# A change to a kernel

A Trainium2 kernel in raw Bass. Each change is traced through the code before it is run; then its result is given, and at the end why.

## The inputs

From the reference program:

~~~python
kernel_name = 'mk_prb_d1_jaxref_r2_d10c29'
_drawn_inputs = setup_inputs
def setup_inputs(seed: int=0):
    np.random.seed(seed)
    _w = jnp.asarray
    def _L0_attn_setup():
        import jax, jax.numpy as jnp
        import numpy as np
        B, S, D, H = (4, 1024, 512, 16)
        HD = D // H
        key = jax.random.key(seed)
        ks = jax.random.split(key, 5)
        s = 1.0 / np.sqrt(D)
        return {'x': jax.random.normal(ks[0], (B, S, D), dtype=jnp.float32), 'W_attn': jax.random.normal(ks[1], (D, 3 * D), dtype=jnp.float32) * s, 'b_attn': jnp.zeros((3 * D,), dtype=jnp.float32), 'W_proj': jax.random.normal(ks[2], (D, D), dtype=jnp.float32) * s, 'b_proj': jnp.zeros((D,), dtype=jnp.float32)}
    _L0_attn_in = _L0_attn_setup()
    def _L0_ffn_setup():
        import jax, jax.numpy as jnp
        import numpy as np
        BLOCK = 16
        _GRID = jnp.array([0.0, 0.5, 1.0, 1.5, 2.0, 3.0, 4.0, 6.0], dtype=jnp.float32)
        _MID = jnp.array([0.25, 0.75, 1.25, 1.75, 2.5, 3.5, 5.0], dtype=jnp.float32)
        def fp4_quant_dequant(x):
            shape = x.shape
            xb = x.reshape(shape[:-1] + (shape[-1] // BLOCK, BLOCK))
            scale = jnp.max(jnp.abs(xb), axis=-1, keepdims=True) / 6.0
            scale = jnp.maximum(scale, jnp.float32(1e-12))
            xn = xb / scale
            idx = jnp.searchsorted(_MID, jnp.abs(xn))
            q = _GRID[idx] * jnp.sign(xn) * scale
            return q.reshape(shape)
        def fp4_linear(x, w):
            xq = fp4_quant_dequant(x)
            wq = fp4_quant_dequant(w)
            return jnp.einsum('bsk,nk->bsn', xq, wq)
        key = jax.random.key(seed)
        k1, k2, k3, k4 = jax.random.split(key, 4)
        H, I = (512, 1408)
        x = jax.random.normal(k1, (4, 2048, H), dtype=jnp.float32)
        w_gate = jax.random.normal(k2, (I, H), dtype=jnp.float32) * 0.02
        w_up = jax.random.normal(k3, (I, H), dtype=jnp.float32) * 0.02
        w_down = jax.random.normal(k4, (H, I), dtype=jnp.float32) * 0.02
        return {'x': x, 'w_gate': w_gate, 'w_up': w_up, 'w_down': w_down}
    _L0_ffn_in = _L0_ffn_setup()
    _d = {'L0_attn_x': _L0_attn_in['x'], 'L0_attn_W_attn': _L0_attn_in['W_attn'], 'L0_attn_b_attn': _L0_attn_in['b_attn'], 'L0_attn_W_proj': _L0_attn_in['W_proj'], 'L0_attn_b_proj': _L0_attn_in['b_proj'], 'L0_ffn_w_gate': _L0_ffn_in['w_gate'], 'L0_ffn_w_up': _L0_ffn_in['w_up'], 'L0_ffn_w_down': _L0_ffn_in['w_down']}
    _x0 = _d['L0_attn_x']
    _d['L0_attn_x'] = jax.random.normal(jax.random.fold_in(jax.random.key(seed), 1), (8, 1024, 512), dtype=_x0.dtype)
    del _x0
    return _d
def setup_inputs(seed=0):
    import zlib
    import numpy as np
    out = dict(_drawn_inputs(seed))
    spreads = {'L0_attn_b_attn': (0.0, 0.1), 'L0_attn_b_proj': (0.0, 0.1)}
    factors = {}
    for name, (base, spread) in spreads.items():
        noise = np.random.default_rng([zlib.crc32(name.encode()), seed]).standard_normal(out[name].shape)
        drawn = base * np.exp(spread * noise) if base else spread * noise
        out[name] = jnp.asarray(drawn.astype(out[name].dtype))
    for name, factor in factors.items():
        out[name] = (out[name] * factor).astype(out[name].dtype)
    return out
~~~

## The kernel

This version passes the check below. Parts that the changes do not touch are left out, as marked.

~~~python
from contextlib import ExitStack
import concourse.bass as bass
from concourse import mybir
P = 128
ALU = mybir.AluOpType
ACT = mybir.ActivationFunctionType
AX = mybir.AxisListType
F32 = mybir.dt.float32
F32R = mybir.dt.float32r
BF16 = mybir.dt.bfloat16
HEADS = 16
EPS = 1e-5
MASKED = -1e30
# ... lines 14 to 21 left out
    def after(self, name, shape, dt=F32):
# ... lines 23 to 32 left out
def attention(nc, ctx, banks, memory, shared, x, w_attn, b_attn, w_proj, b_proj, w_gate, w_up, w_down, qk_scratch, ones_scratch,
              inv_scratch, wp_scratch, acc, wq):
    B, S, D = x.shape
    HD = D // HEADS
    KC = D // P
    ST = S // P
    HG = P // HD
    G = HEADS // HG
    PAIRS = HEADS // 2
    HP = 2 * HD
    QC = 512
    NQ = S // QC
# ... lines 45 to 50 left out
    def parts_of(kt):
        first, parts = kt * P + DIAG, []
        while S - first >= QC - P:
            n = min(QC, S - first)
            parts += [(range(h, h + 1), first, n) for h in range(2)]
            first += n
        if first < S:
            parts.append((range(2), first, S - first))
        return [*parts, (range(2), kt * P, min(DIAG, S - kt * P))]
# ... lines 60 to 62 left out
    ST_RING, SLOTS, XR, RES = 3, 4, 4, 6
# ... lines 64 to 68 left out
    PT_COLS = 2 * P * sum(ST - k for k in range(RINGED - 1))
# ... lines 70 to 100 left out
    AHEAD = 2 * NQ
    QK = [(g, r, c) for c in range(NQ) for g in range(AHEAD // 2) for r in range(2)]
    QK += [(g, r, c) for g in range(AHEAD // 2, G) for r in range(2) for c in range(NQ)]
    GROUP0 = max(i for i, (g, _, _) in enumerate(QK) if g == 0) + 1
# ... lines 105 to 107 left out
    PROJ = [(use.rstrip("0123456789"), int(use.lstrip("TQKV"))) for use in PROJ]
    DENSE = [use for use in PROJ if use[0] != "T"] + [("P", k) for k in range(ST)]
    DN = {use: i for i, use in enumerate(DENSE)}
    ND = len(DENSE)
    assert NQ == 2 and XR == PER and AHEAD == ST - XR and len(QK) == NQK and len(PROJ) == NQK + ST + ST - XR
    assert ND % 2 == 0
    F = w_gate.shape[0]
    FC = F // P
# ... lines 116 to 118 left out
    LEFT = [(UP, FC - 1), *((DOWN, u) for u in range(B - 1, FC))]
    REST = [(0, FC - B + 1, GATE, B - 1), (FC - B + 1, B - 1, UP, B - 1)]
    assert UNITS == B * PER_BATCH + 1 and D == KC * P and PER_BATCH == 4 and len(LEFT) == PER_BATCH + 1
    NB = D // BLK
    sb = memory.after
    def sem(name):
        return ctx.enter_context(nc.semaphore(name))
    norm_stats = sb("norm_stats", [P, B * ST, 2])
    wa = sb("wa", [P, 2, KC, 3 * D], F32R)
    stack01 = sb("stack01", [P, 2, 4, S], F32R)
    left01 = memory.over("left01", [P, 2, 4, S], F32, "stack01")
    arena = sb("arena", [P, 2, KC, S], F32R)
    stage = sb("stage", [P, 2, 2, QC])
    v = sb("v", [P, ST, D])
    pt = sb("pt", [P, PT_COLS])
    mx = sb("mx", [P, P])
    mr = sb("mr", [TILES, 2, P], F32R)
    xs = sb("xs", [P, XR, D])
    yt = sb("yt", [P, G, S])
    yt_low = memory.over("yt_low", [P, G, S], F32R, "yt")
    wp = sb("wp", [P, KC, D])
    row_mask = memory.over("row_mask", [P, S], BF16, "wp")
    bqk = sb("bqk", [P, 2 * G])
    bvc = sb("bvc", [P, KC])
    bp = sb("bp", [P, D])
    st6 = sb("st6", [P, 2, 6])
    mv = sb("mv", [P, ST, 2])
    den = sb("den", [P, 2 * S // P])
    inv = sb("inv", [P, 2 * S // P])
    rob = sb("rob", [P, 4, D])
    ones = sb("ones", [P, HD])
    ident = sb("ident", [P, P])
    identb = sb("identb", [P, P], BF16)
    causal = sb("causal", [P, P], BF16)
    small = sb("small", [P, 3])
    eps, carrier, mhalf = (small[:, i:i + 1] for i in range(3))
    shared.xsc = sb("xsc", [P, 3, D // BLK])
    ps_s = banks.enter_context(nc.psum_tensor("ps_s", [P, S], F32))
    ps_st = banks.enter_context(nc.psum_tensor("ps_st", [P, ST_RING, 512], F32))
    ps_y = banks.enter_context(nc.psum_tensor("ps_y", [P, QC], F32))
# ... lines 159 to 168 stand in the diff
    bn_tile = sem("a_bn_tile")
    var_eps = sem("a_var_eps")
    rstd = sem("a_rstd")
    normed = sem("a_normed")
    kept = sem("a_kept")
    d_full = sem("a_d_full")
    t_full = sem("a_t_full")
    t_hi, t_lo = sem("a_t_hi"), sem("a_t_lo")
    qk_hi, qk_lo = sem("a_qk_hi"), sem("a_qk_lo")
    qk_out = [sem(f"a_qk_out{i}") for i in range(2)]
    v_done = sem("a_v_done")
    stack_in = [sem(f"a_stack_in{i}") for i in range(SLOTS)]
    s_full = sem("a_s_full")
    row_mask_in = sem("a_row_mask_in")
    row_zeroed = sem("a_row_zeroed")
    s_max = sem("a_s_max")
# ... lines 185 to 193 left out
    bias_cols, bias_full, bias_sum = sem("a_bias_cols"), sem("a_bias_full"), sem("a_bias_sum")
# ... lines 195 to 201 left out
    p_hi, p_lo, p_out, p_in = sem("a_p_hi"), sem("a_p_lo"), sem("a_p_out"), sem("a_p_in")
# ... lines 203 to 213 left out
    ONE = 1
    assert ST - RES == 2
    LOOPED = [*x_in, bn_part, bn_tile, var_eps, rstd, normed, kept, d_full, t_full, t_hi, t_lo, qk_hi, qk_lo, *qk_out,
              v_done, *stack_in, s_full, s_max, m_full, m_hi, m_lo, m_in, st_full, st_exp, pv_done, summed_up, first_sums, den_full,
              den_copy, den_in, inverted, last_inverted, inv_out, inv_in, y_div, y_hi, y_lo_first, y_lo_last, p_in, *res_in, o_res, o_sum, *o_out,
              *q_in, q_chain, q_t, q_abs, q_d, q_q, q_full, q_hi, q_lo, *q_out]
    DMA = 16
    LOADS = 7
    def res_tile(k, final):
        i = res_place(k, final)
        return res[:, i] if i < 2 else stage[:, :, :, :].rearrange("p a c n -> p (a c) n")[:, i - 2]
    def res_place(k, final):
        return k % 2 if final else k % RES
    def res_turn(b, k, final):
        if final:
# ... lines 229 to 236 stand in the diff
    SPLIT = G - 1
    def wp_halves(slot):
        return stack01[:, slot].rearrange("p a (c n) -> p (a c) n", n=D)[:, 0:2 * SPLIT]
    yt_high = stack01[:, 1, 0:SPLIT]
    assert G == 4 and D * 2 == S
    OUT_BANKS = 3
    def bank(kind, i):
        if kind == "P":
            return [ps_dense[:, 0], ps_dense[:, 1], ps_s[:, QC:S]][i % OUT_BANKS]
        return ps_dense[:, DN[kind, i] % 2]
    ob, res = rob[:, 0:2], rob[:, 2:4]
    dn = ob[:, 0]
    tail = rob[:, 1:4].rearrange("p a n -> p (a n)")
    def v_head(t, p, h):
        first = (2 * p + h) * HD
# ... lines 252 to 265 left out
    def exps(kt):
        cols = (ST - kt) * P
        a = pt[:, PT0[kt]:PT0[kt] + 2 * cols] if kt < RINGED else tail[:, TAIL0[kt]:TAIL0[kt] + 2 * cols]
# ... lines 269 to 274 left out
        first = (h + 2 * s) * HD
# ... lines 276 to 278 left out
    def scores_bank(p, n):
        if n % 2 == 0:
            return ps_s[:, :]
        return ps_st[:, ST_RING - 1] if p == 0 or (p == 1 and n < AHEAD_OF_ALL) else ps_dense[:, 0]
    def maxima_bank(p):
        return ps_s[:, 0:P] if p == 0 else ps_dense[:, 0, 0:P]
    def y_bank(p):
        return ps_dense[:, 1] if p % 2 == 0 else ps_y[:, :]
# ... lines 287 to 289 left out
    unit_space = [pt[:, i * 5 * D:(i + 1) * 5 * D].rearrange("p (a n) -> p a n", a=5) for i in range(2)]
    unit_scales = [pt[:, 10 * D + i * 3 * NB:10 * D + (i + 1) * 3 * NB].rearrange("p (a n) -> p a n", a=3) for i in range(2)]
# ... lines 292 to 297 left out
        matrix, first = rest
# ... lines 299 to 307 left out
    def beside_projection(final):
        return (3, 4) if final else (2, 3)
    def filled(eng, b, kind, i):
        eng.wait_ge(d_full, ONE + b * ND + DN[kind, i] + 1)
    def x_bank(t):
        return ps_st[:, t % ST_RING]
    TWOS = [("QK", 8, 0), ("QK", 8, 2), ("QK", 9, 1), ("QK", 10, 0), ("QK", 10, 2), ("QK", 11, 1), ("QK", 12, 0), ("QK", 12, 2)]
    BESIDE = {at: [(0, 2 * i), (0, 2 * i + 1)] for i, at in enumerate(TWOS)}
    BESIDE["QK", 14, 0] = "MAX"
    for i, at in enumerate([("QK", 14, 1), ("QK", 15, 1), ("V", 6, 1)]):
        BESIDE[at] = [(1, 2 * i), (1, 2 * i + 1)]
    assert len(TWOS) * 2 == TILES and AHEAD_OF_ALL >= EARLY + FLAT[:FLAT.index("S0")].count("T")
# ... lines 320 to 326 stand in the diff
        for b in range(B):
            body(b, b == B - 1)
    def rest_of(b):
        for first, end, matrix, unit in REST:
            if first <= b < end:
                return matrix, unit - first
    def batches_and_rest_in_line(body):
        for first, end, matrix, unit in REST:
            for b in range(first, end):
                body(b, False, (matrix, unit - first))
        body(B - 1, True, None)
    def batches_and_rest(eng, body):
        for first, end, matrix, unit in REST:
            with eng.Fori(first, end) as b:
                body(b, False, (matrix, unit - first))
        body(B - 1, True, None)
# ... lines 343 to 350 stand in the diff
            sp.sem_inc(s, ONE)
        sp.dma_start(bvc[:, :], b_attn[2 * D:3 * D].rearrange("(g p) -> p g", p=P),
                     allow_slow_non_contiguous=True).then_inc(b_load, DMA)
        sp.dma_start(bqk[:, :], b_attn[0:2 * D].rearrange("(g p) -> p g", p=P),
                     allow_slow_non_contiguous=True).then_inc(b_load, DMA)
        sp.dma_start(bp[:, :], b_proj.unsqueeze(0).to_broadcast([P, D])).then_inc(b_load, DMA)
# ... lines 357 to 363 stand in the diff
        def body(b, final, rest):
            for t in range(XR, ST):
                load_x(b, t)
            def load_unit(i):
                matrix, u = unit_of(b, rest, i)
                space = unit_space[i % 2][:, 0]
                if matrix == DOWN:
                    space = space.rearrange("p (r n) -> p r n", n=P)
                sp.dma_start(space, weights(matrix, u)).then_inc(q_in[i % 2], DMA)
            def store_unit(i):
                matrix, u = unit_of(b, rest, i)
                sp.wait_ge(q_lo, ONE + turn(b, i) + 1)
# ... lines 376 to 380 left out
            def stack_loads(p):
# ... lines 382 to 385 left out
                loads.append((stack(p)[KS:KM, 2:4], ones_scratch.unsqueeze(1).to_broadcast([2, 2, S])))
# ... lines 387 to 398 left out
            for i, (g, r, c) in enumerate(QK):
# ... lines 400 to 446 left out
            for p in range(PAIRS):
                if p == PAIRS - 1 and final:
                    sp.wait_ge(s_max, ONE + (b + 1) * PAIRS * TILES)
                    sp.dma_start(wp[:, 0], rows[:, 0]).then_inc(p_load, DMA)
# ... lines 451 to 460 left out
                if p == PAIRS - 3:
# ... lines 462 to 464 left out
                    else:
                        for t in range(XR):
                            load_x(b + 1, t)
                if p == PAIRS - 2 and not final:
                    sp.wait_ge(st_exp, ONE + b * PAIRS * NPARTS + (PAIRS - SLOTS + 1) * NPARTS)
                    for half in range(2):
                        sp.dma_start(wp_halves(0)[:, half * SPLIT:(half + 1) * SPLIT].bitcast(F32),
# ... lines 472 to 485 left out
        batches_and_rest(sp, body)
    def gpsimd(pool):
# ... lines 488 to 493 left out
        pool.memset(ones[:, :], 1.0).then_inc(consts, 1)
        pool.wait_ge(zeroed, 1)
        for m in (ident, identb):
            pool.affine_select(out=m[:, :], in_=m[:, :], compare_op=ALU.not_equal, fill=1.0,
                               base=0, pattern=[[-1, P]], channel_multiplier=1)
        pool.affine_select(out=causal[:, :], in_=causal[:, :], compare_op=ALU.is_ge, fill=MASKED,
                           base=0, pattern=[[-1, P]], channel_multiplier=1).then_inc(consts, 1)
        pool.wait_ge(consts, 2)
        def inv_std(b, t, n=1):
            pool.wait_ge(bn_tile, ONE + b * ST + t + n)
            var = mv[:, t:t + n, 1]
            nc.gpsimd.tensor_tensor(var, var, eps[:, :].to_broadcast([P, n]), ALU.add).then_inc(var_eps, n)
# ... lines 506 to 523 stand in the diff
            def x_and_bias(t):
                pool.wait_ge(res_in[res_place(t, final)], ONE + res_turn(b, t, final) * DMA)
                nc.gpsimd.tensor_tensor(res_tile(t, final), res_tile(t, final), bp[:, :], ALU.add).then_inc(o_res, 1)
            def sum_up(p, kt):
                pool.wait_ge(st_exp, ONE + b * PAIRS * NPARTS + p * NPARTS + PART0[kt + 1])
                if kt > 1:
                    pool.wait_ge(summed_up, ONE + b * SUMS + SUMS0[p] + kt - 1)
                both = both_sums(p, final)
                cols = slice(kt * P, S)
                if kt == 1:
                    nc.gpsimd.tensor_tensor(both[:, :, cols], exps(0)[:, :, cols], exps(1), ALU.add).then_inc(summed_up, 1)
                else:
                    nc.gpsimd.tensor_tensor(both[:, :, cols], both[:, :, cols], exps(kt), ALU.add).then_inc(summed_up, 1)
            for i in range(2):
                pool.wait_ge(qk_out[i], ONE + b * (NQK // 2) * DMA + (NQK // 2) * DMA)
            for p in range(PAIRS):
                if p == PAIRS - 1 and not final:
                    inv_std(b + 1, 0, XR)
                if summed_in(p, final) is not None:
                    pool.wait_ge(den_full, ONE + b * PAIRS + summed_in(p, final) + 1)
                for kt in SUM_ORDER[:summed(p) - 1]:
                    sum_up(p, kt)
                if p == PAIRS - 1 and not final:
                    low_of_y(SPLIT - 1)
            pool.wait_ge(bias_sum, 1)
            for t in range(ST):
                x_and_bias(t)
        batches(pool, body)
    def vector(dve):
        def stats(b, t):
            dve.wait_ge(x_in[t % XR], ONE + b * (ST // XR) * DMA + (t // XR + 1) * DMA)
            nc.vector.bn_stats(st6[:, t % 2], xs[:, t % XR]).then_inc(bn_part, 1)
            if t == 0:
                dve.wait_ge(kept, ONE + b)
            dve.wait_ge(bn_part, ONE + b * ST + t + 1)
            nc.vector.memset(carrier[:, :], 0.0)
            nc.vector.bn_aggr(mv[:, t], st6[:, t % 2]).then_inc(bn_tile, 1)
        def norm(b, t):
            dve.wait_ge(rstd, ONE + b * ST + t + 1)
            nc.vector.tensor_scalar(xs[:, t % XR], xs[:, t % XR], mv[:, t, 0:1], mv[:, t, 1:2],
                                    ALU.subtract, ALU.mult).then_inc(normed, 1)
        def low_of_x(b, t):
            dve.wait_ge(t_hi, ONE + b * ST + t + 1)
# ... lines 567 to 594 stand in the diff
                dve.wait_ge(s_full, ONE + b * PAIRS * TILES + p * TILES + n + 1)
                keys = (q + 1) * P
                row = scores_bank(p, n)[:, 0:keys]
                nc.vector.tensor_tensor_reduce(row, row, row_mask[:, S - keys:S], -1.0, LARGEST, ALU.add, ALU.min,
                                               mx[:, h * ST + q:h * ST + q + 1]).then_inc(s_max, 1)
            def split_max(p):
                dve.wait_ge(m_full, ONE + b * PAIRS + p + 1)
                dve.wait_ge(m_in, ONE + b * PAIRS * 2 * DMA + p * 2 * DMA)
                nc.vector.tensor_copy(mr[:, 0], maxima_bank(p)[0:TILES, :]).then_inc(m_hi, 1)
                dve.wait_ge(m_hi, ONE + b * PAIRS + p + 1)
                nc.vector.tensor_tensor(mr[:, 1], maxima_bank(p)[0:TILES, :], mr[:, 0].bitcast(F32),
                                        ALU.subtract).then_inc(m_lo, 1)
# ... lines 607 to 620 left out
            def divide(p, halves=(0, 1)):
# ... lines 622 to 627 left out
                for s in halves:
                    rows = slice(s * HP, (s + 1) * HP)
                    nc.vector.tensor_tensor(by_tile(yt[first:first + HP, p // 2])[:, s::2], by_tile(y_bank(p)[rows]),
                                            by_tile(ob[rows, 0]), ALU.mult).then_inc(y_div, 1)
            def low_of_y(g):
                dve.wait_ge(y_hi, ONE + b * SPLIT * 2 + (g + 1) * 2)
                nc.vector.tensor_tensor(yt_low[:, g], yt[:, g], yt_high[:, g].bitcast(F32), ALU.subtract).then_inc(y_lo_first, 1)
            def add(k):
# ... lines 636 to 641 left out
                nc.vector.tensor_tensor(ob[:, k % 2], bank("P", k), res_tile(k, final), ALU.add).then_inc(o_sum, 1)
            def low_of_qk(i):
                g, r, c = QK[i]
                dve.wait_ge(qk_hi, ONE + b * NQK + i + 1)
                nc.vector.scalar_tensor_tensor(out=stage[:, i % 2, 1].bitcast(F32R), in0=bank("QK", i),
                                               scalar=bqk[:, r * G + g:r * G + g + 1],
                                               in1=stage[:, i % 2, 0], op0=ALU.add,
                                               op1=ALU.subtract).then_inc(qk_lo, 1)
            def v_of(t):
                filled(dve, b, "V", t)
                nc.vector.tensor_copy(v[:, t], bank("V", t)).then_inc(v_done, 1)
# ... lines 653 to 668 left out
            def round_unit(i):
# ... lines 670 to 672 left out
                link(n, 5, nc.vector.scalar_tensor_tensor(out=d, in0=a, scalar=1.5 * ROUND, in1=t, op0=ALU.max, op1=ALU.add))
                nc.vector.scalar_tensor_tensor(out=d, in0=a, scalar=1.5 * ROUND, in1=d, op0=ALU.max,
                                               op1=ALU.subtract).then_inc(q_d, 1)
                dve.wait_ge(q_d, ONE + n + 1)
                nc.vector.tensor_tensor(in_blocks(t), in_blocks(d), wide(sc[:, 1]), ALU.mult).then_inc(q_q, 1)
            def low_of_unit(i):
# ... lines 679 to 681 left out
                nc.vector.tensor_tensor(unit_space[i % 2][:, 4].bitcast(F32R), ps_y[:, :], unit_space[i % 2][:, 3],
                                        ALU.subtract).then_inc(q_lo, 1)
# ... lines 684 to 686 left out
            aside = {("QK", 0): [(stats, b, 4)], ("QK", 1): [(norm, b, 4), (stats, b, 5)],
                     ("QK", 2): [(norm, b, 5), (stats, b, 6)], ("QK", 3): [(norm, b, 6), (stats, b, 7)],
                     ("V", 0): [(norm, b, 7), (keep,)]}
            for use in PROJ:
                kind, i = use
                for third in range(2):
                    if BESIDE.get((*use, third)) == "MAX":
                        split_max(0)
                    else:
                        for tile in BESIDE.get((*use, third), ()):
                            row_max(*tile)
                last = list(BESIDE.get((*use, 2), ()))
                if last:
                    row_max(*last.pop(0))
# ... lines 701 to 706 stand in the diff
                    scale_unit(0)
                if use == ("QK", 4):
                    round_unit(0)
                if use == ("QK", 5):
                    scale_unit(1)
                if use == ("V", 3):
                    round_unit(1)
                if use == ("V", 4):
                    low_of_unit(0)
                if use == ("V", 5):
                    low_of_unit(1)
                if final:
                    if use == ("QK", 7):
                        scale_unit(2)
                    if use == ("QK", 8):
                        round_unit(2)
                    if use == ("QK", 10):
                        low_of_unit(2)
            due = 0
            for p in range(PAIRS):
                for step in VECTOR_STEPS.split():
# ... lines 728 to 734 left out
                    elif step == "INV":
# ... lines 736 to 739 left out
                        if p == PAIRS - 1 and not final:
                            for g in range(1, SPLIT - 1):
                                low_of_y(g)
                            for t in range(XR):
# ... lines 744 to 746 left out
                    elif step == "MAX":
                        if p + 1 < PAIRS:
                            split_max(p + 1)
                        if p == PAIRS - 2 and not final:
                            for t in range(XR):
# ... lines 752 to 757 left out
            if not final:
                for t in range(XR - 1):
                    low_of_x(b + 1, t)
# ... lines 761 to 763 left out
            for k in range(ST):
                add(k)
                if k == 0 and not final:
                    low_of_x(b + 1, XR - 1)
                if k == 0:
                    scale_unit(one)
                if k == 1:
                    round_unit(one)
                if k == 2:
                    scale_unit(two)
                if k == 3:
                    round_unit(two)
                if k == 4:
                    low_of_unit(one)
# ... lines 778 to 792 stand in the diff
        def body(b, final, rest):
            def high_of_y(n):
                g, cols = n // 2, slice(n % 2 * QC, (n % 2 + 1) * QC)
                act.wait_ge(y_div, ONE + b * PAIRS * 2 + (g + 1) * 4)
                nc.scalar.activation(yt_high[:, g, cols], yt[:, g, cols], ACT.Copy).then_inc(y_hi, 1)
            def magnitudes(i):
                n = turn(b, i)
                act.wait_ge(q_t, ONE + n + 1)
                nc.scalar.activation(unit_space[i % 2][:, 2], unit_space[i % 2][:, 1], ACT.Abs, scale=ROUND).then_inc(q_abs, 1)
            def high_of_unit(i):
                n = turn(b, i)
                act.wait_ge(q_out[i % 2], ONE + slot_turns(b, i) * 2 * DMA)
                act.wait_ge(q_full, ONE + n + 1)
                nc.scalar.activation(unit_space[i % 2][:, 3].bitcast(F32R), ps_y[:, :], ACT.Copy).then_inc(q_hi, 1)
# ... lines 807 to 811 left out
            for kind, i in PROJ:
                if (kind, i) == ("QK", 4):
                    magnitudes(0)
                if (kind, i) == ("QK", 6):
# ... lines 816 to 818 left out
                if (kind, i) == ("QK", 5) and b == 0:
                    act.wait_ge(p_lo, 1)
                    for half in range(2):
                        act.dma_start(wp_scratch[half],
                                      wp_halves(1)[:, half * SPLIT:(half + 1) * SPLIT].bitcast(F32)).then_inc(p_out, DMA)
                if (kind, i) == ("QK", 8) and final:
                    magnitudes(2)
                if (kind, i) == ("QK", 10) and final:
# ... lines 827 to 829 left out
                if kind != "QK":
                    continue
                g, r, _ = QK[i]
                act.wait_ge(qk_out[i % 2], ONE + b * (NQK // 2) * DMA + (i // 2) * DMA)
                filled(act, b, "QK", i)
                nc.scalar.activation(stage[:, i % 2, 0].bitcast(F32R), bank("QK", i), ACT.Identity,
# ... lines 836 to 847 left out
            for p in range(PAIRS):
                for kt in range(ST):
# ... lines 850 to 856 left out
                    if kt == RINGED:
# ... lines 858 to 865 left out
                        nc.scalar.activation(both_sums(p, final)[:, :, 0:P], exps(0)[:, :, 0:P], ACT.Copy).then_inc(first_sums, 1)
                    for i, (heads, q, n) in enumerate(PARTS[kt]):
                        w = p * NPARTS + PART0[kt] + i
                        act.wait_ge(st_full, ONE + b * PAIRS * NPARTS + w + 1)
                        if len(heads) == 1:
                            nc.scalar.activation(exps(kt)[:, heads[0], q - kt * P:q - kt * P + n], ps_st[:, w % ST_RING, 0:n],
                                                 ACT.Exp, scale=SCALE).then_inc(st_exp, 1)
                        else:
                            nc.scalar.activation(exps(kt)[:, :, q - kt * P:q - kt * P + n],
                                                 ps_st[:, w % ST_RING, 0:2 * n].rearrange("p (h n) -> p h n", h=2),
                                                 ACT.Exp, scale=SCALE).then_inc(st_exp, 1)
                    if p == PAIRS - 2 and kt < (SPLIT - 1) * 2 and not final:
# ... lines 878 to 883 left out
            else:
                for n in range((SPLIT - 1) * 2, SPLIT * 2):
# ... lines 886 to 889 left out
            if not final:
                for t in range(XR):
# ... lines 892 to 908 left out
            high_of_unit(two)
            if final:
                store_unit(b, rest, two)
        batches_and_rest_in_line(body)
    def tensor(pe):
        pe.wait_ge(consts, 2)
        def transpose_x(b, t):
            pe.wait_ge(t_lo, ONE + b * ST + max(t - ST_RING + 1, 0))
            pe.wait_ge(normed, ONE + b * ST + t + 1)
            for k in range(KC):
                last = nc.tensor.transpose(x_bank(t)[:, k * P:(k + 1) * P], xs[:, t % XR, k * P:(k + 1) * P],
                                           ident[:, :])
# ... lines 921 to 931 stand in the diff
                if kind == "P" and i >= OUT_BANKS:
                    pe.wait_ge(o_sum, ONE + b * ST + i - OUT_BANKS + 1)
                    return
                if kind == "P" and i == OUT_BANKS - 1:
                    pe.wait_ge(s_max, ONE + (b + 1) * PAIRS * TILES)
                    return
                n = DN[kind, i] - 2
                if n < 0:
                    if b:
                        pe.wait_ge(o_sum, ONE + (b - 1) * ST + ST + n + 1)
                    return
                k, j = DENSE[n]
                s, per = {"QK": (qk_lo, NQK), "V": (v_done, ST)}[k]
                pe.wait_ge(s, ONE + b * per + j + 1)
            def beside(use, third):
                tiles = BESIDE.get((*use, third), ())
# ... lines 948 to 952 left out
            def split_product(use, left, right):
                terms = [(k, lh, rh) for k in range(KC) for lh, rh in ((0, 0), (0, 1), (1, 0))]
                for n, (k, lh, rh) in enumerate(terms):
                    if n in (len(terms) // 3, 2 * len(terms) // 3):
                        beside(use, n * 3 // len(terms) - 1)
                    last = nc.tensor.matmul(bank(*use), left(lh, k), right(rh, k), start=n == 0, stop=n == len(terms) - 1)
                last.then_inc(d_full, 1)
                beside(use, 2)
# ... lines 961 to 982 left out
            def transpose_unit(i):
# ... lines 984 to 986 left out
                for k in range(KC):
                    last = nc.tensor.transpose(ps_y[:, k * P:(k + 1) * P], unit_space[i % 2][:, 1, k * P:(k + 1) * P],
                                               ident[:, :])
                last.then_inc(q_full, 1)
            def transposed_scores(p, kt, i):
# ... lines 992 to 995 left out
                if w == ST_RING - 1:
                    pe.wait_ge(s_max, ONE + b * PAIRS * TILES + TILES + AHEAD_OF_ALL)
                pe.wait_ge(st_exp, ONE + b * PAIRS * NPARTS + max(w - ST_RING + 1, 0))
                diagonal = q == kt * P
                for j, h in enumerate(heads):
                    last = nc.tensor.matmul(ps_st[:, w % ST_RING, j * n:(j + 1) * n], stack(p)[0:KM, 2 + h, kt * P:(kt + 1) * P],
# ... lines 1002 to 1004 left out
            def mask_transposed(p, kt, i):
                heads, _, n = PARTS[kt][i]
                w = p * NPARTS + PART0[kt] + i
                if len(heads) == 1:
                    nc.tensor.matmul(ps_st[:, w % ST_RING, 0:P], causal[:, :], identb[:, :], start=False,
                                     stop=True).then_inc(st_full, 1)
                else:
                    nc.tensor.matmul(ps_st[:, w % ST_RING, 0:2 * n].rearrange("p (h n) -> p h n", h=2)[:, :, 0:P], causal[:, :],
# ... lines 1013 to 1034 left out
                                                start=True, stop=summed(p) >= ST - 1 + s)
                for kt in range(summed(p), ST):
                    for s in range(2):
                        if parity_tiles(kt, s) >= ST:
                            continue
                        for h in range(2):
                            last = nc.tensor.matmul(by_tile(den_bank(p)[y_rows(h, s), y_cols(kt, s)]), ones[:, :],
                                                    exps_of_parity(kt, h, s), start=False, stop=kt == ST - 2 + s)
                last.then_inc(den_full, 1)
            split = 0
            for use in PROJ:
                kind, i = use
                if kind == "T":
# ... lines 1048 to 1053 stand in the diff
                if kind == "QK":
                    g, r, c = QK[i]
                    split_product(use, lambda l, k: wa[:, l, k, r * D + g * P:r * D + (g + 1) * P],
                                  lambda l, k: arena[:, l, k, c * QC:(c + 1) * QC])
                else:
                    split_product(use, lambda l, k: arena[:, l, k, i * P:(i + 1) * P],
                                  lambda l, k: wa[:, l, k, 2 * D:3 * D])
                if use == ("V", 3):
                    transpose_unit(0)
                if use == ("V", 5):
                    transpose_unit(1)
                if use == ("QK", 9) and final:
                    transpose_unit(2)
            due = 0
            for p in range(PAIRS):
                for u in range(ST):
                    for step in STEPS[u].split():
                        if step[0] == "S":
# ... lines 1072 to 1093 left out
            if not final:
                for t in range(XR - 1):
# ... lines 1096 to 1098 left out
            def output(k, groups):
                rows = slice(OUT[k] * P, (OUT[k] + 1) * P)
                for g in groups:
                    terms = [(yt[:, g, rows], wp[:, g])]
                    if not final and g < SPLIT:
                        high, low = yt_high[:, g, rows], yt_low[:, g, rows]
                        terms = [(high, wp_halves(0)[:, g]), (high, wp_halves(0)[:, SPLIT + g]), (low, wp_halves(0)[:, g])]
                    for i, (left, right) in enumerate(terms):
                        last = nc.tensor.matmul(bank("P", k), left, right, start=g == 0 and i == 0,
                                                stop=g == G - 1 and i == len(terms) - 1)
# ... lines 1109 to 1111 left out
            if final:
                pe.wait_ge(p_load, 2 * DMA)
            else:
                pe.wait_ge(p_in, ONE + (b + 1) * 2 * DMA)
                pe.wait_ge(y_lo_first, ONE + (b + 1) * (SPLIT - 1))
# ... lines 1117 to 1123 left out
            for k in range(ST):
# ... lines 1125 to 1129 left out
                if k == 0 and not final:
                    transpose_x(b + 1, XR - 1)
# ... lines 1132 to 1134 left out
        batches_in_line(body)
    def all_quantised(eng):
        for i in range(2):
            eng.wait_ge(q_out[i], ONE + (UNITS + 1 - i) // 2 * 2 * DMA)
    def all_added(eng):
        for i in range(2):
            eng.wait_ge(o_out[i], ONE + B * (ST // 2) * DMA)
    def projected(eng):
        eng.wait_ge(o_sum, ONE + B * ST)
    def last_bank_read(eng):
        eng.wait_ge(o_sum, ONE + (B - 1) * ST + ST - OUT_BANKS + 1)
    def x_read(eng):
        eng.wait_ge(t_lo, ONE + B * ST)
# ... lines 1148 to 1152 left out
def feed_forward(nc, ctx, memory, shared, x, F, acc, wq, out):
    N, D = x.shape
    KC, FC = D // P, F // P
# ... lines 1156 to 1160 left out
    DMA = 16
    def sem(name):
        return ctx.enter_context(nc.semaphore(name))
    over = memory.over
    wgu = over("wgu", [P, 2, 2 * FC, D], F32R, "wa")
    wd = over("wd", [P, 2, FC, D], F32R, "arena", 2 * 2 * FC * D * 4 - 2 * KC * 3 * D * 4 - 2 * 4 * 2 * D * 4)
    xqt = over("xqt", [P, 2, KC, P], F32R, "v", 3 * D * 2 * 4)
    xt = over("xt", [P, D], F32, "xs")
    xq = over("xq", [P, D], F32, "xs", D * 4)
    xa = over("xa", [P, D], F32, "xs", 2 * D * 4)
    xd = over("xd", [P, D], F32, "xs", 3 * D * 4)
    h = over("h", [P, F], F32, "pt")
    ht = over("ht", [P, F], F32, "pt", F * 4)
    ha = over("ha", [P, F], F32, "pt", 2 * F * 4)
    hd = over("hd", [P, F], F32, "pt", 3 * F * 4)
    hs = over("hs", [P, 3, F // BLK], F32, "pt", 4 * F * 4)
    hqt = over("hqt", [P, 2, FC, P], F32R, "yt")
    at = over("at", [P, D], F32, "yt", 2 * FC * P * 4)
    ot = over("ot", [P, D], F32, "yt", 2 * FC * P * 4 + D * 4)
    silu = over("silu", [P, 3, 512], F32, "wp")
# ... lines 1181 to 1183 left out
    ps_o = ctx.enter_context(nc.psum_tensor("f_ps_o", [P, D], F32))
# ... lines 1185 to 1203 left out
    def quantise(chain, base, src, t, d, a, sc, scaled, absed, abs_value, done, free=lambda: None,
                 aside=lambda: None):
        step = [0]
        def link(ins):
            step[0] += 1
            ins.then_inc(chain, 1)
            nc.vector.wait_ge(chain, base + step[0])
# ... lines 1211 to 1218 left out
        link(nc.vector.scalar_tensor_tensor(out=d, in0=a, scalar=1.5 * ROUND, in1=t, op0=ALU.max, op1=ALU.add))
        nc.vector.scalar_tensor_tensor(out=d, in0=a, scalar=1.5 * ROUND, in1=d, op0=ALU.max,
                                       op1=ALU.subtract).then_inc(done[0], 1)
# ... lines 1222 to 1230 left out
        half, first, units = PIECES[p]
# ... lines 1232 to 1234 left out
    def sync(sp):
# ... lines 1236 to 1250 left out
        with sp.Fori(4, NT) as t:
# ... lines 1252 to 1267 left out
    def quantise_x(dve, t):
# ... lines 1269 to 1271 left out
        nc.vector.tensor_scalar(xd[:, :], xt[:, :], norm_stats[:, bass.ds(t, 1), 0], norm_stats[:, bass.ds(t, 1), 1],
                                ALU.subtract, ALU.mult).then_inc(x_n, 1)
# ... lines 1274 to 1276 left out
    def low_of_x(dve, t):
        dve.wait_ge(xt_hi, t + 1)
        nc.vector.tensor_tensor(xqt[:, 1], ps[:, 2, 0].rearrange("p (k n) -> p k n", k=KC),
                                xqt[:, 0].bitcast(F32), ALU.subtract).then_inc(xt_lo, 1)
    def vector(dve):
# ... lines 1282 to 1295 left out
        def low_of_h(t, n):
# ... lines 1297 to 1299 left out
            nc.vector.tensor_tensor(hqt[:, 1, f:f + k], slot, hqt[:, 0, f:f + k].bitcast(F32),
                                    ALU.subtract).then_inc(ht_lo, 1)
        def add(t):
# ... lines 1303 to 1306 left out
            nc.vector.tensor_tensor(ot[:, :], ps_o[:, :], at[:, :], ALU.add).then_inc(o_add, 1)
        def step(t, first=False, second=False, last=False):
# ... lines 1309 to 1315 left out
            if not first and not second:
                add(t - 2)
# ... lines 1318 to 1320 left out
            if not last:
# ... lines 1322 to 1324 left out
                low_of_x(dve, t + 1)
        step(0, first=True)
        step(1, second=True)
        with dve.Fori(2, NT - 1) as t:
# ... lines 1329 to 1333 left out
        quantise_last_h(1, lambda: add(NT - 2))
        low_of_h(NT - 1, 0)
        low_of_h(NT - 1, 1)
        add(NT - 1)
    shared.quantise_first = lambda dve: quantise_x(dve, 0)
    shared.low_of_first = lambda dve: low_of_x(dve, 0)
# ... lines 1340 to 1342 left out
    def high_of_x(act, t):
        act.wait_ge(xt_full, t + 1)
        nc.scalar.activation(xqt[:, 0], ps[:, 2, 0].rearrange("p (k n) -> p k n", k=KC), ACT.Copy).then_inc(xt_hi, 1)
    shared.abs_first = lambda act: abs_x(act, 0)
    shared.high_of_first = lambda act: high_of_x(act, 0)
    def scalar(act):
# ... lines 1349 to 1355 left out
        def high_of_h(t, n):
# ... lines 1357 to 1359 left out
            nc.scalar.activation(hqt[:, 0, f:f + k], slot, ACT.Copy).then_inc(ht_hi, 1)
        def step(t, first=False, last=False):
# ... lines 1362 to 1375 left out
        step(0, first=True)
        with act.Fori(1, NT - 1) as t:
# ... lines 1378 to 1385 left out
    def transpose_x(pe, t):
        pe.wait_ge(x_q, t + 1)
        for k in range(KC):
# ... lines 1389 to 1391 left out
    def tensor(pe):
# ... lines 1393 to 1397 left out
        def gate_up(t, c):
            f, n = CH[c]
            for gu in range(2):
                terms = [(k, a, b) for k in range(KC) for a, b in ((0, 0), (0, 1), (1, 0))]
# ... lines 1402 to 1415 left out
        def step(t, first=False, second=False, last=False):
# ... lines 1417 to 1441 left out
        step(0, first=True)
        step(1, second=True)
        with pe.Fori(2, NT - 1) as t:
# ... lines 1445 to 1453 left out
def layer(nc, x, w_attn, b_attn, w_proj, b_proj, w_gate, w_up, w_down, out):
    B, S, D = x.shape
    groups = D // P
    with ExitStack() as ctx:
        qk_scratch = nc.dram_tensor("qk_scratch", (2, 2, groups, P, S), F32).ap()
        ones_scratch = nc.dram_tensor("ones_scratch", (2, S), F32).ap()
        inv_scratch = nc.dram_tensor("inv_scratch", (2, S), F32).ap()
        wp_scratch = nc.dram_tensor("wp_scratch", (2, P, groups - 1, D), F32).ap()
        acc = nc.dram_tensor("acc_scratch", (B, S, D), F32).ap()
        wq = nc.dram_tensor("wq_scratch", (2, P, 3 * (w_gate.shape[0] // P), D), F32).ap()
        flat = "b s d -> (b s) d"
        memory, shared = Memory(nc), Shared()
        with ExitStack() as banks:
            attend = attention(nc, ctx, banks, memory, shared, x, w_attn, b_attn, w_proj, b_proj, w_gate, w_up, w_down,
# ... lines 1468 to 1507 left out
~~~

## The check

Each version is built for the chip and then run in the instruction-level simulator with its race detector on. The run must end, and the outputs must be finite and agree with the reference within bounds. A version can fail by a data race, a semaphore race, a deadlock, NaN or inf, wrong values, a read of memory that it has not written, or a refusal by the build. The simulator fills memory that was never written with NaN and refuses most reads of bytes that still belong to an earlier tile.

## Change 1, to the kernel above

~~~diff
--- before.py
+++ after.py
@@ -159,10 +159,11 @@
     ps_dense = banks.enter_context(nc.psum_tensor("ps_dense", [P, 2, 512], F32))
     zeroed = sem("a_zeroed")
     consts = sem("a_consts")
-    w_load = [sem(f"a_w_load{i}") for i in range(KC)]
+    W_PIECES = 3
+    w_load = [sem(f"a_w_load{i}") for i in range(W_PIECES)]
     b_load = sem("a_b_load")
     p_load = sem("a_p_load")
-    w_hi, w_lo = sem("a_w_hi"), sem("a_w_lo")
+    w_hi, w_lo, w_lo_last = sem("a_w_hi"), sem("a_w_lo"), sem("a_w_lo_last")
     ones_out = sem("a_ones_out")
     x_in = [sem(f"a_x_in{i}") for i in range(XR)]
     bn_part = sem("a_bn_part")
@@ -229,8 +230,16 @@
             return b * 2 + k // 2 + 1
         return b * 2 + k // RES + 1 if k % RES < 2 else b + 1
     LOADS_AFTER = {GROUP0 - 1: LOADS, 6: 1, 7: 1, 8: 1, 9: 1, 10: 2, 11: 1}
-    def w_stage(k):
-        return pt[:, k * 3 * D:(k + 1) * 3 * D]
+    HALF = D // 2
+    def w_piece(a, i):
+        if i == 1:
+            return a[:, :, 2 * D:3 * D].rearrange("p k (r n) -> p k r n", r=2)
+        first = 0 if i == 0 else HALF
+        return a[:, :, 0:2 * D].rearrange("p k (r n) -> p k r n", r=2)[:, :, :, first:first + HALF]
+    def w_stage(i):
+        if i == 1:
+            return yt[:, :, P:P + D].rearrange("p k (r n) -> p k r n", r=2)
+        return v[:, i * 2:i * 2 + KC].rearrange("p k (r n) -> p k r n", r=2)
     def stack(p):
         s = p % SLOTS
         return stack01[:, s] if s < 2 else arena[:, s - 2]
@@ -320,7 +329,8 @@
     NEEDS = {("QK", i): (c + 1) * PER for i, (_, _, c) in enumerate(QK)}
     NEEDS.update({("V", t): t + 1 for t in range(ST)})
     def batches(eng, body):
-        with eng.Fori(0, B - 1) as b:
+        body(0, False, first=True)
+        with eng.Fori(1, B - 1) as b:
             body(b, False)
         body(B - 1, True)
     def batches_in_line(body):
@@ -343,8 +353,10 @@
     def sync(sp):
         for t in range(XR):
             sp.dma_start(xs[:, t], x[0, t * P:(t + 1) * P, :]).then_inc(x_in[t], DMA)
-        for k in range(KC):
-            sp.dma_start(w_stage(k), w_attn[k * P:(k + 1) * P, :]).then_inc(w_load[k], DMA)
+        w_rows = w_attn.rearrange("(k p) n -> p k n", p=P)
+        for i in range(W_PIECES):
+            for k in range(KC):
+                sp.dma_start(w_stage(i)[:, k], w_piece(w_rows, i)[:, k]).then_inc(w_load[i], DMA)
         rows = w_proj.rearrange("(k p) n -> p k n", p=P)
         sp.dma_start(wp[:, :, :], rows).then_inc(p_load, DMA)
         for s in LOOPED:
@@ -357,7 +369,6 @@
         sp.wait_ge(consts, 1)
         sp.dma_start(ones_scratch.rearrange("o (t n) -> (o t) n", n=HD), ones[0:2 * S // HD, :]).then_inc(ones_out, DMA)
         sp.wait_ge(ones_out, DMA)
-        sp.wait_ge(w_lo, KC)
         def load_x(b, t):
             sp.wait_ge(t_hi, ONE + b * ST + max(t - XR + 1, 0))
             sp.dma_start(xs[:, t % XR], x[b, t * P:(t + 1) * P, :]).then_inc(x_in[t % XR], DMA)
@@ -506,18 +517,25 @@
             pool.wait_ge(var_eps, ONE + b * ST + t + n)
             nc.gpsimd.tensor_tensor(var, var, mhalf[:, :].to_broadcast([P, n]), ALU.pow).then_inc(rstd, n)
         inv_std(0, 0, XR)
-        pool.wait_ge(p_hi, 1)
-        nc.gpsimd.tensor_tensor(wp_halves(1)[:, SPLIT:], wp[:, 0:SPLIT], wp_halves(1)[:, 0:SPLIT].bitcast(F32),
-                                ALU.subtract).then_inc(p_lo, 1)
-        pool.wait_ge(p_lo, 1)
-        pool.wait_ge(bias_full, 1)
-        pool.memset(row_mask[:, :], 0.0).then_inc(row_zeroed, 1)
-        pool.wait_ge(row_zeroed, 1)
-        pool.affine_select(out=row_mask[:, S - P:S], in_=row_mask[:, S - P:S], compare_op=ALU.is_ge, fill=MASKED,
-                           base=0, pattern=[[-1, P]], channel_multiplier=1).then_inc(row_mask_in, 1)
-        def body(b, final):
+        pool.wait_ge(w_hi, W_PIECES)
+        for k in range(KC):
+            nc.gpsimd.tensor_tensor(w_piece(wa[:, 1], 2)[:, k], w_stage(2)[:, k], w_piece(wa[:, 0], 2)[:, k].bitcast(F32),
+                                    ALU.subtract).then_inc(w_lo_last, 1)
+        def masks_and_halves():
+            pool.wait_ge(p_hi, 1)
+            nc.gpsimd.tensor_tensor(wp_halves(1)[:, SPLIT:], wp[:, 0:SPLIT], wp_halves(1)[:, 0:SPLIT].bitcast(F32),
+                                    ALU.subtract).then_inc(p_lo, 1)
+            pool.wait_ge(p_lo, 1)
+            pool.wait_ge(bias_full, 1)
+            pool.memset(row_mask[:, :], 0.0).then_inc(row_zeroed, 1)
+            pool.wait_ge(row_zeroed, 1)
+            pool.affine_select(out=row_mask[:, S - P:S], in_=row_mask[:, S - P:S], compare_op=ALU.is_ge, fill=MASKED,
+                               base=0, pattern=[[-1, P]], channel_multiplier=1).then_inc(row_mask_in, 1)
+        def body(b, final, first=False):
             for t in range(XR, ST):
                 inv_std(b, t)
+            if first:
+                masks_and_halves()
             def low_of_y(g):
                 pool.wait_ge(y_hi, ONE + b * SPLIT * 2 + SPLIT * 2)
                 nc.gpsimd.tensor_tensor(yt_low[:, g], yt[:, g], yt_high[:, g].bitcast(F32), ALU.subtract).then_inc(y_lo_last, 1)
@@ -567,28 +585,23 @@
             cols = slice(t * P, (t + 1) * P)
             nc.vector.tensor_tensor(arena[:, 1, :, cols], x_bank(t).rearrange("p (k n) -> p k n", k=KC),
                                     arena[:, 0, :, cols].bitcast(F32), ALU.subtract).then_inc(t_lo, 1)
-        def low_of_w(k):
-            dve.wait_ge(w_hi, k + 1)
-            nc.vector.tensor_tensor(wa[:, 1, k], w_stage(k), wa[:, 0, k].bitcast(F32), ALU.subtract).then_inc(w_lo, 1)
+        def low_of_w(i):
+            dve.wait_ge(w_hi, i + 1)
+            for k in range(KC):
+                nc.vector.tensor_tensor(w_piece(wa[:, 1], i)[:, k], w_stage(i)[:, k], w_piece(wa[:, 0], i)[:, k].bitcast(F32),
+                                        ALU.subtract).then_inc(w_lo, 1)
         for t in range(XR):
             stats(0, t)
-        for k in range(2):
-            low_of_w(k)
         for t in range(XR):
             norm(0, t)
-        low_of_w(2)
+        low_of_w(0)
+        for t in range(XR):
+            low_of_x(0, t)
+        low_of_w(1)
         dve.wait_ge(b_load, 3 * DMA)
         dve.wait_ge(consts, 2)
         for k in range(KC):
             nc.vector.tensor_scalar(yt[:, k, 0:P], ident[:, :], 0.0, bvc[:, k:k + 1], ALU.mult, ALU.add).then_inc(bias_cols, 1)
-        for t in range(2):
-            low_of_x(0, t)
-        low_of_w(3)
-        for t in range(2, XR):
-            low_of_x(0, t)
-        dve.wait_ge(bias_full, 1)
-        nc.vector.tensor_tensor(bp[:, :], ps_y[:, :], bp[:, :], ALU.add).then_inc(bias_sum, 1)
-        dve.wait_ge(row_mask_in, 1)
         def body(b, final):
             def row_max(p, n):
                 h, q = TILE[n]
@@ -701,6 +714,10 @@
                 {"T": lambda t: low_of_x(b, t), "QK": low_of_qk, "V": v_of}[kind](i)
                 for tile in last:
                     row_max(*tile)
+                if use == ("QK", 6) and b == 0:
+                    dve.wait_ge(bias_full, 1)
+                    nc.vector.tensor_tensor(bp[:, :], ps_st[:, ST_RING - 1], bp[:, :], ALU.add).then_inc(bias_sum, 1)
+                    dve.wait_ge(row_mask_in, 1)
                 for step, *args in aside.get(use, []):
                     step(*args)
                 if use == ("V", 2):
@@ -778,15 +795,18 @@
             low_of_unit(two)
         batches_in_line(body)
     def scalar(act):
-        for k in range(KC):
-            act.wait_ge(w_load[k], DMA)
-            nc.scalar.activation(wa[:, 0, k], w_stage(k), ACT.Copy).then_inc(w_hi, 1)
+        def high_of_w(i):
+            act.wait_ge(w_load[i], KC * DMA)
+            nc.scalar.activation(w_piece(wa[:, 0], i), w_stage(i), ACT.Copy).then_inc(w_hi, 1)
+        high_of_w(0)
         def high_of_x(b, t):
             act.wait_ge(t_full, ONE + b * ST + t + 1)
             nc.scalar.activation(arena[:, 0, :, t * P:(t + 1) * P],
                                  x_bank(t).rearrange("p (k n) -> p k n", k=KC), ACT.Copy).then_inc(t_hi, 1)
         for t in range(XR):
             high_of_x(0, t)
+        for i in range(1, W_PIECES):
+            high_of_w(i)
         act.wait_ge(p_load, DMA)
         nc.scalar.activation(wp_halves(1)[:, 0:SPLIT], wp[:, 0:SPLIT], ACT.Copy).then_inc(p_hi, 1)
         act.wait_ge(b_load, 3 * DMA)
@@ -921,11 +941,13 @@
             last.then_inc(t_full, 1)
         for t in range(XR):
             transpose_x(0, t)
-        pe.wait_ge(p_load, DMA)
-        for k in range(KC):
-            pe.wait_ge(bias_cols, k + 1)
-            last = nc.tensor.matmul(ps_y[:, :], yt[:, k, 0:P], wp[:, k, :], start=k == 0, stop=k == KC - 1)
-        last.then_inc(bias_full, 1)
+        def bias_of_v():
+            pe.wait_ge(t_lo, ONE + ST)
+            pe.wait_ge(p_load, DMA)
+            for k in range(KC):
+                pe.wait_ge(bias_cols, k + 1)
+                last = nc.tensor.matmul(ps_st[:, ST_RING - 1], yt[:, k, 0:P], wp[:, k, :], start=k == 0, stop=k == KC - 1)
+            last.then_inc(bias_full, 1)
         pe.wait_ge(w_lo, KC)
         def body(b, final):
             def emptied(kind, i):
@@ -1048,6 +1070,13 @@
                     transpose_x(b, i)
                     continue
                 emptied(*use)
+                if b == 0 and use == ("V", 0):
+                    pe.wait_ge(w_lo, 2 * KC)
+                if b == 0 and use == ("QK", 4):
+                    bias_of_v()
+                    pe.wait_ge(w_lo_last, KC)
+                if b == 0 and use == ("QK", 8):
+                    pe.wait_ge(bias_sum, 1)
                 if NEEDS[use] > split:
                     split = NEEDS[use]
                     pe.wait_ge(t_lo, ONE + b * ST + split)
~~~

### Trace

1. The hunks, in order.
 - Semaphores: `w_load` shrinks from four to `W_PIECES = 3`, and `w_lo_last` is new, so the total is unchanged.
 - `w_piece` and `w_stage`: staging of `w_attn` moves from `pt` into `v[:, 0:4]` (piece 0), `yt[:, :, 128:640]` (piece 1) and `v[:, 4:8]` (piece 2).
 - `batches`: batch 0 is peeled with `first=True`; the loop is `Fori(1, B - 1)`.
 - Sync: twelve DMAs replace four, and `sp.wait_ge(w_lo, KC)` goes.
 - Pool: the low part of piece 2; `wp` halves and `row_mask` move into the first body.
 - Vector: lows by piece, bias columns later, `bias_sum` and the `row_mask_in` wait moved to after QK 6.
 - Scalar: highs by piece.
 - Tensor: the bias product moves to QK 4 and from `ps_y` to `ps_st[:, 2]`; waits are added at V 0, QK 4 and QK 8.

2. Do the pieces cover `wa`? D = 512 and HALF = 256. Piece 0 is columns 0:256 and 512:768, piece 1 is 1024:1536, piece 2 is 256:512 and 768:1024. Together they make all 1536. QK reads `r * D + g * P`. With AHEAD = 4, QK 0 to 7 have g in {0, 1}: the last columns are 128:256 and 640:768, inside piece 0. QK 8 is the first with g = 2, columns 256:384, piece 2. V reads 1024:1536, piece 1.

3. Does each first read of `wa` wait for its writer? Piece 0: `pe.wait_ge(w_lo, KC)` is 4, reached by `low_of_w(0)`'s four increments on Vector; those follow `w_hi` ≥ 1. Piece 1: V 0 waits `w_lo` ≥ 8. Piece 2: Pool waits `w_hi` ≥ 3, increments `w_lo_last` four times, and PE waits 4 at QK 4, ahead of QK 8. Both the high and low copies are therefore ordered.

4. Staging bytes. Each `w_load[i]` receives 4 × 16 = 64, and Scalar waits `KC * DMA` = 64, the full total, which the Trainium skill's DMA page requires before the data counts as landed. `v` is [P, 8, 512], so 0:4 and 4:8 fit without overlap. `yt` is [P, 4, 1024]; 128:640 fits and misses the bias columns 0:128.

5. Can `v_of` overwrite weights still needed? V 0 to 3 overwrite piece 0's stage. Scalar's read is behind `w_hi`, Vector's behind `w_lo`, which PE waits on before the product whose `d_full` Vector awaits. V 4 to 7 overwrite piece 2's stage, which Pool reads. That needs V 4 after QK 4 in PROJ, whose construction is left out. Printed use settles it: `scale_unit(1)` is at QK 5 and `round_unit(1)` at V 3, and rounding consumes scaling, so V 3 follows QK 5 and V 4 follows QK 4. PE's `w_lo_last` wait then orders Pool's read before V 4's product and its evacuation.

6. Is `yt` piece 1 safe from `divide`? Vector reads it in `low_of_w(1)` after `w_hi` ≥ 2, PE waits `w_lo` ≥ 8 at V 0, and `divide` runs only in the pair phase. The bias matmul's read of `yt[:, k, 0:P]` is closed by Vector's `bias_full` wait after QK 6.

7. What did the removed `sp.wait_ge(w_lo, KC)` guard? The stage in `pt`, which unit loads overwrite. `pt` holds no weights now. `load_x` keeps its own `t_hi` wait. Stack loads into `stack01[:, 1]` meet `wp_halves(1)`, but those halves leave by Scalar's DMA at QK 5, which still waits `p_lo`; the lines placing the stack load's wait are left out.

8. Bank of the bias product. `ps_st[:, 2]` last held x tile 5 (5 % 3 = 2). `bias_of_v` waits `t_lo` ≥ 9, that is all eight lows, each after its `t_hi`, so both readers have finished. Could that wait hang at QK 4? QK 4 has c = 1, so it needs all eight tiles anyway, and the T uses precede it. The next writer of this bank is score tile n = 1 beside QK 8; `pe.wait_ge(bias_sum, 1)` stands before that product. `ps_st` has no other printed writer between QK 4 and QK 8, and the new output is 512 fp32, one bank.

9. Startup cycle? Vector: stats 0 to 3; Pool `inv_std(0, 0, XR)`; Vector norms; PE transposes 0 to 2, with tile 3 waiting for `t_lo` ≥ 2. Scalar does `high_of_w(0)` first, needing only DMA, then the x highs. Vector does `low_of_w(0)`, then `low_of_x`. Tile 0's low frees tile 3. Scalar then does pieces 1 and 2 with no dependence on PE, reaching `w_hi` = 3. Pool proceeds to `inv_std` for tiles 4 to 7, whose stats Vector gives beside QK 0 to 3. No loop appears.

10. Middle cycle? PE at QK 4 waits for lows, bias columns and `w_lo_last`: all precede. Pool's `masks_and_halves` needs `p_hi` (Scalar, before its body), then `bias_full` (PE, QK 4). Scalar at QK 5 waits `p_lo`, which Pool issues before waiting for `bias_full`. Vector after QK 6 waits `bias_full`, then `row_mask_in`. PE at QK 8 waits `bias_sum`, issued before Vector's row mask wait. Each wait points backward.

11. `row_mask` lies over `wp`. Pool's memset follows `p_hi` and `p_lo` (both readers of `wp`) and `bias_full` (PE's reader of `wp`). Its first reader is `row_max` beside QK 8, after Vector's wait. `bp` is summed after `b_load` ≥ 48 and read by Pool after `bias_sum`.

12. Operand legality. Scalar's piece is [128, 4, 2, 256], partition plus three dims, within the four pairs that the Trainium skill's SBUF page gives. Vector and Pool use [128, 2, 256] per k. Pool touches SBUF only: in the changed lines `wa`, `v`, `wp`, `wp_halves(1)` and `row_mask`. The peeled Pool batch uses b = 0, the loop 1 to 6, then 7: eight batches, with b-based counts unchanged.

13. Weighing. No printed line yields a fault. The riskiest new access is Pool's read of `v[:, 4:8]` against V 4's write, closed by `pe.wait_ge(w_lo_last, KC)` at QK 4; next is the reused score bank, closed by `pe.wait_ge(bias_sum, 1)`. What remains is the left-out PROJ order and stack load waits. The forecast is that the version should pass.

Verdict before the run: it passes the check (chance of passing: 83 in 100).

### Result

The version passed the check.

## Why change 1 passed

A near version failed with a data race:

~~~text
PsumBankConflict: PSUM bank conflict (core 0): PE WRITE(ps_st) and the earlier DVE READ(ps_st) both use PSUM bank 4, partitions 0-31, and nothing orders them: the earlier instruction is DVE instruction #85 and engine PE is only synchronized with DVE instructions through #84.
Prior Instruction I-2321 : DVE TensorTensor wait:S[a_bias_full]>=1 out=[dt.float32@bp_66_set:[[512, 128], [1, 512]]] in=[dt.float32@ps_st_set+1024:[[1536, 128], [1, 512]], dt.float32@bp_66_set:[[512, 128], [1, 512]]] op=AluOpType.add  update:S[a_bias_sum]++1
[cut]
~~~

From that version to this one:

~~~diff
--- before.py
+++ after.py
@@ -1076,4 +1076,6 @@
                     bias_of_v()
                     pe.wait_ge(w_lo_last, KC)
+                if b == 0 and use == ("QK", 8):
+                    pe.wait_ge(bias_sum, 1)
                 if NEEDS[use] > split:
                     split = NEEDS[use]
~~~

The place that could most easily have broken is `ps_st[:, ST_RING - 1]`, where the change puts `bias_of_v`'s output. Vector adds it into `bp` after the QK 6 work of batch 0. Beside QK 8, `scores_bank(0, 1)` gives PE that same bank for a score tile.

PE's waits there, `qk_lo` or `v_done` from two dense uses back in `emptied` among them, do not have to include this addition. The passing version adds `pe.wait_ge(bias_sum, 1)` at QK 8, and the addition itself carries `.then_inc(bias_sum, 1)`.

The near version lacks exactly those two lines. Its message names the TensorTensor reading `ps_st_set+1024`, which is 2 × 512, slot 2. It puts the read in bank 4, the fifth bank: `ps_s` takes two and `ps_st` slot 2 is the third after them. It says PE was synchronised with DVE only through #84, while this read is #85. The PE write is cut off; it is likely the first odd score tile, n = 1.

The deciding rule comes from the message (one bank and partition range used by two engines with no order) and agrees with the PSUM page: TensorE writing and VectorE reading one bank and quadrant together is a collision. The near version was not run on a chip.

The trace in hindsight. The forecast was right. Step 8 decided it: it names slot 2, the next writer n = 1 beside QK 8, and the `bias_sum` wait that stands first. Step 13 ranks this bank only second, after the `v[:, 4:8]` staging.

Step 9 is false in "with no dependence on PE". Each `high_of_w` for pieces 1 and 2 waits on `w_load`, but on Scalar's queue they stand behind four `high_of_x` calls whose `t_full` waits PE meets. No cycle follows, since PE's tile 3 waits for `t_lo` ≥ 2 and `normed` ≥ 5, and neither needs pieces 1 and 2.

Step 5's ordering of V 4 rests on the left-out PROJ and on inference from `round_unit(1)`; step 7's stack loads and step 6's `divide` calls also rest on left-out lines. The pass settles these doubts for the simulator only.

To carry over. When a product is moved into a PSUM bank that another use soon takes over, check that the next TensorE writer is ordered after the instruction that reads the product out, for example by a wait on its semaphore, since a wait on an earlier Vector instruction does not include it.
